# A change to a kernel

A Trainium2 kernel in raw Bass. Each change is traced through the code before it is run; then its result is given, and at the end why.

## The inputs

From the reference program:

~~~python
kernel_name = 'mk_adaln_d2_jaxref_r8_2b1cf7'
~~~

The reference program's inputs, by name, type and shape:

~~~text
L0_attn_query: float32 [4, 1024, 128]
L0_attn_Wq: float32 [128, 128]
L0_attn_bq: float32 [128]
L0_attn_Wk: float32 [128, 128]
L0_attn_bk: float32 [128]
L0_attn_Wv: float32 [128, 128]
L0_attn_bv: float32 [128]
L0_attn_Wo: float32 [128, 128]
L0_attn_bo: float32 [128]
L0_ffn_Wr: float32 [128, 8]
L0_ffn_br: float32 [8]
L0_ffn_W1: float32 [8, 128, 512]
L0_ffn_b1: float32 [8, 512]
L0_ffn_W2: float32 [8, 512, 128]
L0_ffn_b2: float32 [8, 128]
L0_c: float32 [4, 128]
L0_wmod: float32 [128, 768]
L1_attn_Wd_q_w: float32 [128, 64]
L1_attn_Wd_q_b: float32 [64]
L1_attn_Wu_q_w: float32 [64, 128]
L1_attn_Wu_q_b: float32 [128]
L1_attn_Wq_r_w: float32 [64, 128]
L1_attn_Wq_r_b: float32 [128]
L1_attn_Wk_r_w: float32 [128, 128]
L1_attn_Wk_r_b: float32 [128]
L1_attn_Wd_kv_w: float32 [128, 64]
L1_attn_Wd_kv_b: float32 [64]
L1_attn_Wu_k_w: float32 [64, 128]
L1_attn_Wu_k_b: float32 [128]
L1_attn_Wu_v_w: float32 [64, 128]
L1_attn_Wu_v_b: float32 [128]
L1_attn_Wo_w: float32 [128, 128]
L1_attn_Wo_b: float32 [128]
L1_ffn_router_w: float32 [16, 128]
L1_ffn_gate_up_proj: float32 [16, 128, 256]
L1_ffn_down_proj: float32 [16, 128, 128]
L1_ffn_shared_gate_w: float32 [512, 128]
L1_ffn_shared_up_w: float32 [512, 128]
L1_ffn_shared_down_w: float32 [128, 512]
L1_c: float32 [4, 128]
L1_wmod: float32 [128, 768]
~~~

## The kernel

This version passes the check below. Parts that the changes do not touch are left out, as marked.

~~~python
from contextlib import ExitStack
import concourse.bass as bass
import numpy as np
from concourse import mybir
F32, BF16, I32 = mybir.dt.float32, mybir.dt.bfloat16, mybir.dt.int32
ALU = mybir.AluOpType
ACT = mybir.ActivationFunctionType
AX = mybir.AxisListType
P = 128
B, L = 4, 1024
TB = L // P
NT = B * TB
H, HD = 16, 8
# ... lines 14 to 24 left out
INV_SCALE = 1.0 / 12.0
NPART = 6
KROWS = NPART * HD
MROWS = 3
VW = 32
class Link:
    def __init__(self, eng, sem, base=0):
        self.eng, self.sem, self.base, self.n = eng, sem, base, 0
# ... lines 33 to 61 left out
    def sem(self, name):
        self.sems.append(self.nc.alloc_semaphore(self.prefix + name, next(self.numbers)))
        return self.sems[-1]
def wait_apart(eng, sem, value, least=1):
# ... lines 66 to 105 left out
def keep_clock(pe, M, bank, n):
    for _ in range(n):
        pe.matmul(bank[:, 0:P], M.onesb[:], M.onesb[:], start=True, stop=True)
def phase_front(nc, D, M):
    at = turn_order()
    with Names(nc, "fr_") as n:
# ... lines 112 to 131 left out
        hT, hT2 = n.sb("hT", [P, L]), n.sb("hT2", [P, L])
        eq, rq, phiq = [v[:].rearrange("p c t -> p (c t)").bitcast(F32) for v in M.Q]
        ek, phik = [v[:].rearrange("p c t -> p (c t)").bitcast(F32).rearrange("p (t e) -> p t e", e=P) for v in M.K[:2]]
# ... lines 135 to 140 left out
        ctx, ctxT = n.sb("ctx", [P, TB, P]), n.sb("ctxT", [P, L])
        wog, bog = n.sb("wog", [P, B, P]), n.sb("bog", [P, B, P])
        half = [slice(0, 4), slice(4, 8)]
        cols = [slice(0, 512), slice(512, 1024)]
# ... lines 145 to 160 left out
        def tiles_of(b):
            return slice(b * TB, (b + 1) * TB)
        def mod_parts(u):
            return u // 2, ((0, 512), (512, 6 * P))[u % 2]
        with nc.Block() as block:
            @block.sync
            def _(sp):
# ... lines 168 to 185 left out
                for b in range(B):
                    sp.wait_ge(h_ready, b + 1)
                    sp.dma_start(M.hrows0[P + b * L:P + (b + 1) * L, :].rearrange("(t p) e -> p t e", p=P),
# ... lines 189 to 191 left out
            def _(pool):
                link = Link(pool, pool_step)
                def first_rstd(b):
                    pool.wait_ge(var_ready, 1 if b == 0 else 2)
                    pool.tensor_tensor(M.rstd[:, tiles_of(b)], M.ln_v[:, tiles_of(b)], M.half[:, 0:TB], ALU.pow).then_inc(rstd_ready, 1)
                def second_rstd(b):
# ... lines 198 to 211 left out
                    link(pool.tensor_tensor(r, v, M.half[:, 0:TB], ALU.pow))
# ... lines 213 to 240 left out
            def _(dve):
# ... lines 242 to 304 left out
                def positive_k(b, j):
                    dve.wait_ge(k_act, 2 * b + j + 1)
                    dve.scalar_tensor_tensor(out=phik[:, half[j], :], in0=kvb[:, half[j], 0:P], scalar=0.0, in1=ek[:, half[j], :],
# ... lines 308 to 320 left out
                def second_stats(b, j):
# ... lines 322 to 325 left out
                    elif j == 1:
                        variance(tiles_of(b), ins)
                dve.memset(M.zeros[:], 0.0)
                dve.memset(M.half[:], -0.5)
# ... lines 330 to 336 left out
                variance(slice(0, TB), first_stats(0))
# ... lines 338 to 345 left out
                variance(slice(TB, NT), first_stats(3))
# ... lines 347 to 383 left out
            def _(act):
# ... lines 385 to 388 left out
                def turn_hT(b, j):
# ... lines 390 to 394 left out
                    act.activation(hT[:, cols[j]], ps[:], ACT.Identity, bias=M.modcol[:, 0, 0, b:b + 1],
                                   scale=M.modcol[:, 0, 1, b:b + 1]).then_inc(t_out, 1)
                def turn_hT2(b, j):
# ... lines 398 to 400 left out
                    act.activation(hT2[:, cols[j]], ps[:], ACT.Identity, bias=M.modcol[:, 0, 2, b:b + 1],
                                   scale=M.modcol[:, 0, 3, b:b + 1]).then_inc(t_out, 1)
# ... lines 403 to 410 left out
                def exponent_q(b, j):
# ... lines 412 to 414 left out
                    act.activation(eq[:, cols[j]], psQ[:], ACT.Relu, bias=nbq[:, 0:1], scale=-1.0).then_inc(act_step, 1)
                    act.activation(rq[:, cols[j]], psQ[:], ACT.Relu, bias=M.bq0[:, 0:1])
                    act.wait_ge(act_step, 4 * b + 2 * j + 2)
                    act.activation(eq[:, cols[j]], eq[:, cols[j]], ACT.Exp, scale=-1.0).then_inc(q_act, 1)
                def exponent_k(b, j):
# ... lines 420 to 422 left out
                    act.activation(ek[:, half[j], :], kvb[:, half[j], 0:P], ACT.Relu, scale=-1.0).then_inc(act_step, 1)
                    act.wait_ge(act_step, 4 * b + 2 * j + 1)
                    act.activation(ek[:, half[j], :], ek[:, half[j], :], ACT.Exp, scale=-1.0).then_inc(k_act, 1)
                def normalise2(b):
                    act.wait_ge(rstd_ready, B + b + 1)
                    act.wait_ge(t_mm, at["xT", b, 1] + 1)
                    for i in range(b * TB + 4, (b + 1) * TB):
                        ins = act.activation(M.h[:, i, :], M.x[:, i, :], ACT.Identity, bias=nmr[:, i:i + 1], scale=M.rstd[:, i:i + 1])
                    ins.then_inc(norm2_act, 1)
                act.wait_ge(ld_c, 32)
                act.activation(e[:], cT[:], ACT.Exp, scale=-1.0).then_inc(sig_exp, 1)
# ... lines 434 to 467 left out
            def _(pe):
# ... lines 469 to 473 left out
                def turn(kind, b, j):
                    ps = bank(kind, b, j)
                    for t in range(4):
# ... lines 477 to 481 left out
                        else:
                            if t == 0 and kind == "xT":
                                pe.wait_ge(norm1, 2 * b + j + 1)
                            elif t == 0:
# ... lines 486 to 501 left out
                def keys(b, q):
# ... lines 503 to 506 left out
                    elif k == 0:
# ... lines 508 to 596 left out
class Dispatch:
# ... lines 598 to 668 left out
    def other_lanes(self, act):
# ... lines 670 to 675 left out
        for n, q in enumerate(range(4 - self.others, 4)):
            w = self.ohlo[q].shape[1]
            act.wait_ge(self.apart_ready, w * (n + 1))
            act.activation(self.ohlo[q], self.apart[q % 2][:], ACT.Relu, bias=1.0, scale=-1.0).then_inc(self.lo_act, 1)
# ... lines 680 to 728 left out
def phase_ffn0(nc, D, M):
    E, NS = E0, NS0
    with Names(nc, "f0_") as n:
# ... lines 732 to 753 left out
        ohlo = [M.Q[q][:].rearrange("p c (t j) -> p (c t) j", j=P)[:, h * 8:(h + 1) * 8, :] for q in range(2) for h in range(2)]
# ... lines 755 to 757 left out
        with nc.Block() as block:
            @block.sync
            def _(sp):
# ... lines 761 to 781 left out
            def _(pool):
# ... lines 783 to 785 left out
                for k in range(NS):
                    q = k // GT
                    if k % GT == 0:
# ... lines 789 to 792 left out
                        elif q > WINDOW:
# ... lines 794 to 808 left out
            def _(act):
# ... lines 810 to 813 left out
                act.activation(disp.t1[:], disp.t1[:], ACT.Exp).then_inc(exp_done, 1)
# ... lines 815 to 819 left out
                for k in range(NS + 2):
# ... lines 821 to 824 left out
                    elif k < NS and k % GT == 0:
# ... lines 826 to 829 left out
                    if 2 <= k < NS + 2:
# ... lines 831 to 834 left out
                        act.activation(h1T[j % RING][:], h1[j % RING][:], ACT.Relu).then_inc(h1T_ready, 1)
            @block.vector
            def _(dve):
# ... lines 838 to 882 left out
            def _(pe):
# ... lines 884 to 906 left out
                for k in range(NS + LAG_Y):
# ... lines 908 to 915 left out
                    elif k < NS and k % GT == 0:
                        pe.wait_ge(got[q], 16 * GT)
                        if q <= 2:
                            pe.wait_ge(x0T_ready, GT)
                        else:
                            pe.wait_ge(xT_ready, q - 2)
                        for t in range(GT):
                            mm = pe.transpose(psX[q % 2][:, t * P:(t + 1) * P], row_tile(k + t), M.ident[:])
                        mm.then_inc(x_T, 1)
                    if 1 <= k < NS + 1:
                        j = k - 1
                        if j < GT:
                            pe.wait_ge(x0T_ready, j + 1)
                        elif j % GT == 0:
                            pe.wait_ge(xT_ready, j // GT)
                        if j >= 2:
                            pe.wait_ge(h1_ready, j - 1)
                        elif j == 1:
                            pe.wait_ge(modcol_ready, 1)
                        pe.wait_ge(w1_in[j % RING], 16 * (j // RING + 1))
                        for c in range(FC0):
                            mm = pe.matmul(ps1[j % 2][:, c * P:(c + 1) * P], w1[j % RING][:, c * P:(c + 1) * P], xT[j // GT % 2][:, j % GT, :],
                                           start=True, stop=True)
                        mm.then_inc(mm1_done, 1)
                    if k >= LAG_Y:
                        j = k - LAG_Y
                        pe.wait_ge(h1T_ready, j + 1)
                        if j >= 2:
                            pe.wait_ge(y_ready, j - 1)
                        for c in range(FC0):
                            mm = pe.matmul(psY[j % 2][:, 0:P], h1T[j % RING][:, c, :], M.w20[:, bass.ds(expert[j], 1), c, :],
                                           start=(c == 0), stop=(c == FC0 - 1))
                        mm.then_inc(mm2_done, 1)
def fetch(nc, M, kind, expert, j, E):
    _, values = nc.values_load_multi_w_load_instructions(
        M.expert[0:1, j:j + GT], engines=[kind], min_val=0, max_val=E - 1,
        skip_runtime_bounds_check_because="routing clamps them on chip: counts of experts, at most E - 1")
    for t in range(GT):
        expert[j + t] = values[t]
QUAD = 4
# ... lines 956 to 965 stand in the diff
GROUP_IN = 16 * 5
def clear_heads(eng, M):
    eng.memset(M.mp[:], 0.0)
    for v in M.V:
        eng.memset(v[:, :, VC:VC + VW], 0.0)
def load_group(sp, M, g, a):
    for r in range(2):
        for rows, dst in ((M.qk_rows[0], M.Q[a]), (M.qk_rows[1], M.K[a])):
            src = rows[g * QUAD:(g + 1) * QUAD, :, :].rearrange("(p r) c t -> r c p t", r=2)[r]
            sp.dma_start(dst[64 * r:64 * r + KROWS, :, :], src).then_inc(M.group_in[a], 16)
    sp.dma_start(M.V[a][:, :, 0:VC], M.v_rows[g]).then_inc(M.group_in[a], 16)
def declare_heads(M, n):
    M.Q = [n.sb(f"Q{i}", [P, 2, L], BF16) for i in range(NBUF)]
    M.K = [n.sb(f"K{i}", [P, 2, L], BF16) for i in range(NBUF)]
    M.V = [n.sb(f"V{i}", [P, KC, VC + VW], F32) for i in range(NBUF)]
    M.mx = [n.sb(f"mx{i}", [P, QUAD, 4]) for i in range(2)]
    M.mr = n.sb("mr", [P, QUAD * 4])
    M.mp = n.sb("mp", [P, P // (QUAD * 4), QUAD * 4], BF16)
def score_at(s, j):
    return 1 + s * QUAD + j + min((s + KC - 1 - TURN) // KC, NUNITS - 1)
def turn_at(v):
    return 0 if v == 0 else score_at((v - 1) * KC + TURN, QUAD - 1) + 1
def head_at(s, j):
    return (1, 3, 0, 2)[j] if s + AHEAD < NSTEPS else (1, 0, 3, 2)[j]
def phase_project_attention1(nc, D, M):
    NM, BORROWED = 2 * B, 3
    with Names(nc, "p1_") as n:
        ld, ld_ones, ones_set = n.sem("ld_rope"), n.sem("ld_ones"), n.sem("ones_set")
        dve_step, pool_step, var_ready, rstd_ready = n.sem("dve_step"), n.sem("pool_step"), n.sem("var_ready"), n.sem("rstd_ready")
        gathered = [n.sem(f"gathered{i}") for i in range(NM)]
        xn_ready, xn_T, hT_ready, ct_mm, ct_ready, u_mm = (n.sem("xn_ready"), n.sem("xn_T"), n.sem("hT_ready"), n.sem("ct_mm"),
                                                           n.sem("ct_ready"), n.sem("u_mm"))
        k_mm, v_mm, v_out, bias_mm = n.sem("k_mm"), n.sem("v_mm"), n.sem("v_out"), n.sem("bias_mm")
        bv_ready = n.sem("bv_ready")
        full_ready, part1, rest1, part2, part3 = ([n.sem(f"{x}{q}") for q in "qk"] for x in ("full_ready", "part1_", "rest1_", "part2_", "part3_"))
        qk_stored, v_stored = M.qk_stored, M.v_stored
        ones, nmr, bvs = n.sb("ones", [MROWS, L], BF16), n.sb("nmr", [P, NT]), n.sb("bvs", [P, P])
        late = [M.attn[:, u, :] for u in range(BORROWED, 2 * NGRP)]
        rope, weighed = M.attn[:, BORROWED:BORROWED + 4, :].rearrange("p (a c) t -> p a (c t)", a=2), \
            M.attn[:, BORROWED + 4:BORROWED + 6, :].rearrange("p c (t e) -> p (c t) e", e=P)
        xn = [late[6 + i].rearrange("p (t e) -> p t e", e=P) for i in range(2)]
        hT, ctT, ras, rbs = late[8:10], late[10:12], late[12:14], late[14:16]
        full, rest = M.attn[:, BORROWED + 16:BORROWED + 18, :], M.attn[:, BORROWED + 18:BORROWED + 20, :]
        parts = [[n.sb(f"part{i}", [P, 2, L], BF16)[:] for i in range(3)],
                 [M.attn[:, BORROWED + u:BORROWED + u + 2, :].rearrange("p c t -> p (c t)").bitcast(BF16).rearrange("p (k t) -> p k t", k=2)
                  for u in (20, 22, 24)]]
        VCOLS = TB * H * (HD + 1)
        vout = [n.sb("vout", [P, TB, H, HD + 1])[:],
                M.attn[:, BORROWED + 26:BORROWED + 29, :].rearrange("p c t -> p (c t)")[:, 0:VCOLS].rearrange("p (t h d) -> p t h d", t=TB, h=H)]
        psA = [n.ps(f"psA{i}", [P, L]) for i in range(2)]
        psS = [n.ps(f"psS{i}", [P, 512]) for i in range(3)]
        acc = n.ps("acc", [P, 512])
        psT, psC = psA[1][:, 0:512], psA[1][:, 512:1024]
        psR = [[psA[0][:, 0:512], psA[0][:, 512:1024], acc[:]], [p[:] for p in psS]]
        group_in = M.group_in
        a_mm, a_max, m_split = n.sem("a_mm"), n.sem("a_max"), n.sem("m_split")
# ... lines 1022 to 1030 stand in the diff
        def store(eng, b, qk):
            eng.wait_ge(part3[qk], 2 * b + 2)
            blocks = M.qk_rows[qk][b * H:(b + 1) * H, :, :].rearrange("h (d c) t -> (h d) c t", d=HD)
            for part, c0, step, count in RUNS[qk]:
                eng.dma_start(blocks[:, c0:c0 + step * (count - 1) + 1:step, :],
                              parts[b % 2][part][:, qk, :].unsqueeze(1).to_broadcast([P, count, L])).then_inc(qk_stored[qk][b % 2], 16)
        with nc.Block() as block:
            @block.sync
            def _(sp):
                sp.dma_start(rope, D["rope"]).then_inc(ld, 16)
                sp.wait_ge(ones_set, 1)
                for k in M.K:
                    for r in range(2):
                        for p in range(2):
                            sp.dma_start(k[64 * r + KROWS:64 * r + KROWS + MROWS, p, :], ones[0:MROWS, :]).then_inc(ld_ones, 16)
                sp.wait_ge(ld_ones, 16 * 4 * NBUF)
                for b in range(B):
                    if b == 1:
                        for qk in range(2):
                            sp.wait_ge(qk_stored[qk][0], 16 * STORES[qk])
                        sp.wait_ge(v_stored[0], 16 * 4)
                        for a in range(NBUF):
                            load_group(sp, M, a, a)
                    sp.wait_ge(v_out, 2 * b + 2)
                    for q in range(4):
                        sp.dma_start(M.v_rows[b * 4 + q], vout[b % 2][:, :, 4 * q:4 * q + 4, :].rearrange("p t h c -> p t (h c)")).then_inc(v_stored[b % 2], 16)
                    store(sp, b, 0)
                    store(sp, b, 1)
                def maxima(v):
                    a, half = (v // 2) % NBUF, v % 2
                    sp.wait_ge(s_out, turn_at(v) + 1)
                    if v >= 2:
                        sp.wait_ge(m_in[half], 32 * (v // 2))
                    sp.dma_start(M.m_rows[half], mT[:]).then_inc(m_stored, 16)
                    sp.wait_ge(m_stored, 16 * (v + 1))
                    src = M.m_rows[half].rearrange("(c p r t) q -> r c p (t q)", c=MROWS, p=2, r=2)
                    for r in range(2):
                        sp.dma_start(Q[a][64 * r + KROWS:64 * r + KROWS + MROWS, :, half * 512:(half + 1) * 512],
                                     src[r]).then_inc(m_in[half], 16)
                for v in range(NUNITS):
# ... lines 1071 to 1077 left out
                    if v % 2 == 0 and NBUF <= g < NGRP:
                        sp.wait_ge(pv_done, 2 * GSTEPS * (g - NBUF + 1))
                        load_group(sp, M, g, g % NBUF)
                for half in range(2):
                    sp.wait_ge(m_in[half], 32 * (NUNITS // 2))
            @block.gpsimd
            def _(pool):
# ... lines 1085 to 1092 left out
                def rstd(c):
                    tiles = slice(4 * c, 4 * c + 4)
                    pool.wait_ge(var_ready, c + 1)
                    link(pool.tensor_tensor(M.rstd[:, tiles], M.ln_v[:, tiles], M.half[:, tiles], ALU.pow))
                    pool.tensor_tensor(nmr[:, tiles], M.mean[:, tiles], M.rstd[:, tiles], ALU.mult).then_inc(rstd_ready, 1)
                def half(m):
                    j = slice((m % 2) * 512, (m % 2) * 512 + 512)
# ... lines 1100 to 1102 left out
                    pool.wait_ge(full_ready[1], m + 1)
# ... lines 1104 to 1115 left out
                for m in range(NM):
                    if m + 2 < NM:
                        rstd(m + 2)
                    half(m)
                    if m + 4 < NM:
                        gather(m + 4)
                link = Link(pool, at_step)
                for v in range(NUNITS):
                    pool.wait_ge(a_max, 2 * KC * (v + 1))
                    if v >= 1:
                        pool.wait_ge(s_mm, turn_at(v - 1) + 1)
                    m = mx[v % 2][:].rearrange("p h t -> p (h t)")
                    zero = M.zeros[:, 0:QUAD * 4]
# ... lines 1129 to 1134 left out
            def _(dve):
# ... lines 1136 to 1154 left out
                    link(dve.tensor_tensor(v, v, st[:, :, 2], ALU.add))
                    link(dve.tensor_tensor(v, v, st[:, :, 5], ALU.add))
                    dve.tensor_scalar(v, v, 1.0 / P, LN_EPS, ALU.mult, ALU.add).then_inc(var_ready, 1)
                def rotate(m, qk):
                    u, a, s = psR[qk]
                    bu, j = 1 + 3 * qk, slice((m % 2) * 512, (m % 2) * 512 + 512)
                    dve.wait_ge((u_mm, k_mm)[qk], m + 1)
                    dve.scalar_tensor_tensor(out=ras[qk], in0=a, scalar=M.bcol1[:, bu + 1:bu + 2], in1=rope[:, 0, j],
                                             op0=ALU.add, op1=ALU.mult).then_inc(dve_step, 1)
                    link.n += 1
                    link(dve.scalar_tensor_tensor(out=rbs[qk], in0=s, scalar=M.bcol1[:, bu + 2:bu + 3], in1=rope[:, 1, j],
                                                  op0=ALU.add, op1=ALU.mult))
                def whole(m, qk):
                    u, bu = psR[qk][0], 1 + 3 * qk
                    link(dve.tensor_tensor(ras[qk], ras[qk], rbs[qk], ALU.add))
                    if m >= 1:
                        dve.wait_ge(rest1[qk], m)
                        dve.wait_ge(part1[qk], m)
                    dve.scalar_tensor_tensor(out=full[:, qk, :], in0=u, scalar=M.bcol1[:, bu:bu + 1], in1=ras[qk],
                                             op0=ALU.add, op1=ALU.add).then_inc(full_ready[qk], 1)
                for v in vout:
                    dve.memset(v[:, :, :, HD:HD + 1], 1.0)
                dve.memset(ones[:], 1.0).then_inc(ones_set, 1)
                dve.tensor_copy(bvs[:], M.bcol1[:, 7:8].to_broadcast([P, P])).then_inc(bv_ready, 1)
                dve.wait_ge(bias_mm, 1)
                dve.tensor_tensor(M.bo1[:], M.bo1[:], psR[1][0][:, 0:P], ALU.add).then_inc(bv_ready, 1)
                combine(0)
                combine(1)
                dve.wait_ge(ld, 16)
                for m in range(NM):
                    j = slice((m % 2) * 512, (m % 2) * 512 + 512)
                    rotate(m, 0)
                    whole(m, 0)
                    if m + 2 < NM:
                        combine(m + 2)
                    dve.wait_ge(part1[0], m + 1)
                    if m >= 1:
                        dve.wait_ge(part3[0], m)
# ... lines 1193 to 1199 stand in the diff
                        if w == 0 and t == 0 and v >= 2:
                            dve.wait_ge(m_split, v - 1)
                        h, qt = 2 * (w // 4) + t, w % 4
                        dve.tensor_reduce(mx[v % 2][:, h, qt:qt + 1], psA[t][:], AX.X, ALU.max).then_inc(a_max, 1)
            @block.scalar
            def _(act):
                def normalise(m):
                    act.wait_ge(rstd_ready, m + 1)
                    if m >= 2:
                        act.wait_ge(xn_T, m - 1)
                    for t in range(4):
                        i = 4 * m + t
                        ins = act.activation(xn[m % 2][:, t, :], M.x[:, i, :], ACT.Identity, bias=nmr[:, i:i + 1], scale=M.rstd[:, i:i + 1])
                    ins.then_inc(xn_ready, 1)
                def modulated(m):
                    act.wait_ge(xn_T, m + 1)
                    if m >= 2:
                        act.wait_ge(k_mm, m - 1)
                    act.activation(hT[m % 2], psT, ACT.Identity, bias=M.modcol[:, 1, 0, m // 2:m // 2 + 1],
                                   scale=M.modcol[:, 1, 1, m // 2:m // 2 + 1]).then_inc(hT_ready, 1)
                def reduced(m):
                    act.wait_ge(ct_mm, m + 1)
                    act.activation(ctT[m % 2], psT, ACT.Identity, bias=M.bcol1[:, 0:1]).then_inc(ct_ready, 1)
                def values(m):
                    act.wait_ge(v_mm, m + 1)
                    if m % 2 == 0 and m >= 4:
                        act.wait_ge(v_stored[m // 2 % 2], 64 * (m // 4))
                    act.activation(vout[m // 2 % 2][:, 4 * (m % 2):4 * (m % 2) + 4, :, 0:HD], psC.rearrange("p (t h d) -> p t h d", t=4, h=H),
                                   ACT.Copy).then_inc(v_out, 1)
                def split(m, qk):
                    j = slice((m % 2) * 512, (m % 2) * 512 + 512)
                    act.wait_ge(full_ready[qk], m + 1)
                    if m % 2 == 0 and m >= 4:
                        act.wait_ge(qk_stored[qk][m // 2 % 2], 16 * STORES[qk] * (m // 4))
                    act.activation(parts[m // 2 % 2][0][:, qk, j], full[:, qk, :], ACT.Copy).then_inc(part1[qk], 1)
                def second(m, qk):
                    j = slice((m % 2) * 512, (m % 2) * 512 + 512)
                    act.wait_ge(rest1[qk], m + 1)
                    act.activation(parts[m // 2 % 2][1][:, qk, j], rest[:, qk, :], ACT.Copy).then_inc(part2[qk], 1)
                normalise(0)
                modulated(0)
                reduced(0)
                normalise(1)
                for m in range(NM):
                    if m + 1 < NM:
                        modulated(m + 1)
                    values(m)
                    if m + 1 < NM:
                        reduced(m + 1)
                    split(m, 0)
                    second(m, 0)
                    if m + 2 < NM:
                        normalise(m + 2)
                    split(m, 1)
                    second(m, 1)
                def turned(v):
                    k = turn_at(v)
                    act.wait_ge(s_mm, k + 1)
                    if v >= 1:
                        act.wait_ge(m_stored, 16 * v)
                    act.activation(mT[:], psS[k % 3][:].bitcast(BF16)[0:MROWS * QUAD * 4, 0:P], ACT.Copy).then_inc(s_out, 1)
                def evacuate(u):
                    act.wait_ge(pv_done, 2 * KC * (u + 1))
                    if u == BORROWED:
                        for i in range(2):
                            for qk in range(2):
# ... lines 1266 to 1276 stand in the diff
                                       scale=INV_SCALE).then_inc(s_out, 1)
                    if s % KC == 0 and s >= 1:
                        evacuate(s // KC - 1)
                    if s % KC == TURN and s // KC + 1 < NUNITS:
                        turned(s // KC + 1)
                evacuate(NUNITS - 1)
            @block.tensor
            def _(pe):
                def turn(m):
                    pe.wait_ge(xn_ready, m + 1)
                    if m >= 1:
                        pe.wait_ge(ct_ready, m)
                    for t in range(4):
                        mm = pe.transpose(psT[:, t * P:(t + 1) * P], xn[m % 2][:, t, :], M.ident[:])
                    mm.then_inc(xn_T, 1)
                def reduce(m):
                    pe.wait_ge(hT_ready, m + 1)
                    pe.matmul(psT, M.wd1[:], hT[m % 2], start=True, stop=True).then_inc(ct_mm, 1)
                pe.wait_ge(bv_ready, 1)
                pe.matmul(psR[1][0][:, 0:P], bvs[:], M.wo1[:], start=True, stop=True).then_inc(bias_mm, 1)
                pe.wait_ge(var_ready, 1)
                keep_clock(pe, M, psC, 48)
                turn(0)
                keep_clock(pe, M, psC, 12)
                reduce(0)
                keep_clock(pe, M, psC, 10)
                for m in range(NM):
                    ct, h = ctT[m % 2], hT[m % 2]
                    pe.wait_ge(ct_ready, m + 1)
                    if m >= 1:
                        pe.wait_ge(full_ready[0], m)
                    for k in range(3):
                        mm = pe.matmul(psR[0][k], M.wuq1[:, k * P:(k + 1) * P], ct, start=True, stop=True)
                    mm.then_inc(u_mm, 1)
                    if m + 1 < NM:
                        turn(m + 1)
                    if m >= 1:
                        pe.wait_ge(v_out, m)
                    for t in range(4):
                        mm = pe.matmul(psC[:, t * P:(t + 1) * P], ct[:, t * P:(t + 1) * P], M.wukv1[:, P:2 * P], start=True, stop=True)
                    mm.then_inc(v_mm, 1)
                    if m + 1 < NM:
                        reduce(m + 1)
                    if m >= 1:
                        pe.wait_ge(full_ready[1], m)
                    else:
                        pe.wait_ge(bv_ready, 2)
                    pe.matmul(psR[1][0], M.wukv1[:, 0:P], ct, start=True, stop=True)
                    for k in range(2):
                        mm = pe.matmul(psR[1][1 + k], M.wkr1[:, k * P:(k + 1) * P], h, start=True, stop=True)
                    mm.then_inc(k_mm, 1)
                def a_part(s, t, c):
# ... lines 1329 to 1347 stand in the diff
                        pe.wait_ge(s_out, k - 2)
                    pe.wait_ge(m_split, v + 1)
                    pe.transpose(psS[k % 3][:].bitcast(BF16)[:, 0:P], mp[:].rearrange("p c m -> p (c m)"),
                                 M.identb[:]).then_inc(s_mm, 1)
                def scores(s, j):
                    g, half, kc, h, k = s // GSTEPS, (s % GSTEPS) // KC, s % KC, head_at(s, j), score_at(s, j)
                    rows = slice(64 * (h % 2), 64 * (h % 2) + KROWS + MROWS)
                    if kc == 0 and j == 0:
                        pe.wait_ge(m_in[half], (g + 1) * 32)
                    if k >= 3:
                        pe.wait_ge(s_out, k - 2)
# ... lines 1359 to 1367 stand in the diff
                    cols = slice(part * 256, (part + 1) * 256)
                    for h in range(QUAD):
                        mm = pe.matmul(acc[VW * h:VW * (h + 1), cols], V[g % NBUF][:, kc, h * (HD + 1):h * (HD + 1) + VW],
# ... lines 1371 to 1384 stand in the diff
                                a_part(s + AHEAD, t, c)
                            if s < NSTEPS:
                                scores(s, 2 * t + c)
                        if t == 1 and s % KC == TURN and s // KC + 1 < NUNITS:
                            turn(s // KC + 1)
                        if s >= 1:
                            values(s - 1, t)
def phase_output1(nc, D, M):
    with Names(nc, "o1_") as n:
        num_T, ctx_ready, ctx_T, ctxT_ready = n.sem("num_T"), n.sem("ctx_ready"), n.sem("ctx_T"), n.sem("ctxT_ready")
        o_mm, added, wog_ready, pool_step, dve_step = n.sem("o_mm"), n.sem("added"), n.sem("wog_ready"), n.sem("pool_step"), n.sem("dve_step")
        bog_added, stats_ready, rstd_ready = n.sem("bog_added"), n.sem("stats_ready"), n.sem("rstd_ready")
        var_d = n.sb("var_d", [P, TB])
        psN = [n.ps(f"psN{i}", [P, 1024]) for i in range(2)]
        psC = [n.ps(f"psC{i}", [P, 512]) for i in range(2)]
        psO = [n.ps(f"psO{i}", [P, 512]) for i in range(2)]
        NP = NT // 2
        wog, bog = n.sb("wog", [P, B, P]), n.sb("bog", [P, B, P])
        rden = [n.sb(f"rden{i}", [P, 2, H]) for i in range(2)]
        ctx = [n.sb(f"ctx{i}", [P, 2, P]) for i in range(2)]
        ctxT = [n.sb(f"ctxT{i}", [P, 2 * P]) for i in range(2)]
        with nc.Block() as block:
            @block.gpsimd
            def _(pool):
                link = Link(pool, pool_step)
                def rstd(b):
                    tiles = slice(b * TB, (b + 1) * TB)
                    st, v, mean, r = M.stats[:, tiles, :], M.ln_v[:, tiles], M.mean[:, tiles], M.rstd[:, tiles]
                    pool.wait_ge(stats_ready, b + 1)
                    link(pool.tensor_tensor(var_d[:], st[:, :, 1], st[:, :, 4], ALU.subtract))
                    pool.tensor_tensor(mean, st[:, :, 1], st[:, :, 4], ALU.add)
                    link(pool.tensor_tensor(v, var_d[:], var_d[:], ALU.mult))
                    link(pool.tensor_scalar(v, v, P / 4.0, None, ALU.mult))
                    pool.tensor_scalar(mean, mean, -0.5, None, ALU.mult)
                    link(pool.tensor_tensor(v, v, st[:, :, 2], ALU.add))
                    link(pool.tensor_tensor(v, v, st[:, :, 5], ALU.add))
                    link(pool.tensor_scalar(v, v, 1.0 / P, LN_EPS, ALU.mult, ALU.add))
                    link(pool.tensor_tensor(r, v, M.half[:, tiles], ALU.pow))
# ... lines 1423 to 1432 left out
            def _(pe):
                for k in range(NP + 2):
                    if k < NP:
                        if k >= 2:
                            pe.wait_ge(ctx_ready, k - 1)
                        for i in (2 * k, 2 * k + 1):
                            b, half, qt = i // TB, (i % TB) // 4, i % 4
                            for quad in range(4):
                                u = (b * 4 + quad) * 2 + half
                                mm = pe.transpose(psN[k % 2][:, (i % 2) * 512 + quad * P:(i % 2) * 512 + (quad + 1) * P],
                                                  M.attn[:, u, qt * P:(qt + 1) * P], M.ident[:])
# ... lines 1444 to 1467 left out
            def _(act):
                def normalise(i):
                    act.wait_ge(rstd_ready, i // TB + 1)
                    act.activation(M.h[:, i, :], M.x[:, i, :], ACT.Identity, bias=M.nmr[:, i:i + 1], scale=M.rstd[:, i:i + 1])
# ... lines 1472 to 1480 left out
            def _(dve):
# ... lines 1482 to 1511 left out
class Shared:
    def __init__(self, n, M, banks):
        self.M, self.banks = M, banks
        self.g_mm, self.u_mm, self.silu_done = n.sem("g_mm"), n.sem("u_mm"), n.sem("silu_done")
        self.m_ready, self.d_mm, self.scaled, self.x_added = n.sem("m_ready"), n.sem("d_mm"), n.sem("scaled"), n.sem("x_added")
# ... lines 1517 to 1520 left out
        self.t = [n.sb(f"part{i}", [P, 4, P]) for i in range(2)]
# ... lines 1522 to 1527 left out
    def up(self, pe, k):
# ... lines 1529 to 1531 left out
        elif k >= EARLY * FCS + 2:
# ... lines 1533 to 1548 left out
    def gate(self, dve, k):
        c, f = k // FCS, k % FCS
        if c >= 2 and f == 0:
            dve.wait_ge(self.d_mm, c - 1)
# ... lines 1553 to 1559 left out
    def down(self, pe, c):
        if c == 1:
            pe.wait_ge(self.u_out, EARLY * FCS)
        elif c == 2:
            pe.wait_ge(self.scaled, 1)
        elif c >= EARLY + 2:
# ... lines 1566 to 1572 left out
        mm.then_inc(self.d_mm, 1)
    def last_down(self, pe, c):
        pe.wait_ge(self.scaled, c - 1)
        for t in range(4):
# ... lines 1577 to 1583 left out
            if t % 2 == 1:
                mm.then_inc(self.d_mm, 1)
    def last_finish(self, dve, c, half):
        M, tiles = self.M, slice(2 * half, 2 * half + 2)
        dve.wait_ge(self.d_mm, c + 1 + half)
        if half == 0:
            dve.wait_ge(self.x_added, c - 1)
        gb = M.mod[:, 1, c // 2, GB * P:(GB + 1) * P].unsqueeze(1).to_broadcast([P, 2, P])
        dve.tensor_tensor(self.t[c % 2][:, tiles, :], self.banks[7 - half][:, 2 * half * P:(2 * half + 2) * P].rearrange("p (t e) -> p t e", t=2),
                          gb, ALU.mult).then_inc(self.scaled, 1)
        dve.wait_ge(self.scaled, c + 1 + half)
        xh = M.x[:, 4 * c + 2 * half:4 * c + 2 * half + 2, :]
        dve.tensor_tensor(xh, xh, self.t[c % 2][:, tiles, :], ALU.add).then_inc(self.x_added, 1)
    def finish(self, dve, c):
        M = self.M
        dve.wait_ge(self.d_mm, c + 1)
# ... lines 1600 to 1606 left out
def phase_ffn1(nc, D, M):
    E, NS, NC = E1, NS1, 2 * B
    with Names(nc, "f1_") as n:
# ... lines 1610 to 1645 left out
        with nc.Block() as block:
            @block.sync
            def _(sp):
# ... lines 1649 to 1652 left out
                for b in (B - 1, *range(B - 1)):
# ... lines 1654 to 1657 left out
                    sp.dma_start(hrows[P + b * L:P + (b + 1) * L, :].rearrange("(t p) e -> p t e", p=P),
# ... lines 1659 to 1667 left out
                for c in range(NC):
                    rows = D["out"][c // 2].rearrange("(t p) e -> p t e", p=P)
                    for half in range(2 if c == NC - 1 else 1):
                        t0, t1 = (2 * half, 2 * half + 2) if c == NC - 1 else (0, 4)
                        sp.wait_ge(x_steps, c + 1)
                        sp.wait_ge(shared.x_added, c + 1 + half)
                        sp.dma_start(rows[:, 4 * (c % 2) + t0:4 * (c % 2) + t1, :],
# ... lines 1675 to 1677 left out
            def _(pool):
                link = Link(pool, pool_step)
                pool.wait_ge(var_ready, 1)
                last = slice(NT - TB, NT)
                link(pool.tensor_tensor(M.rstd[:, last], M.ln_v[:, last], M.half[:, last], ALU.pow))
                pool.wait_ge(mean_ready, 1)
                pool.tensor_tensor(M.nmr[:, last], M.mean[:, last], M.rstd[:, last], ALU.mult).then_inc(rstd_ready, 1)
                rows = M.h[:, (B - 1) * TB:B * TB, :]
                pool.wait_ge(h_T, 2 * B)
                link(pool.tensor_tensor(rows, rows, M.mod[:, 1, B - 1, CB * P:(CB + 1) * P].unsqueeze(1).to_broadcast([P, TB, P]), ALU.mult))
                link(pool.tensor_tensor(rows, rows, M.mod[:, 1, B - 1, SB * P:(SB + 1) * P].unsqueeze(1).to_broadcast([P, TB, P]), ALU.add))
                pool.wait_ge(gate_ready, 1)
                pool.tensor_tensor(rows, rows, M.gate[:, (B - 1) * TB:B * TB].unsqueeze(2).to_broadcast([P, TB, P]),
# ... lines 1691 to 1716 left out
            def _(act):
                def normalise(b):
                    if b == B - 1:
                        act.wait_ge(rstd_ready, 1)
                    for i in range(b * TB + (SPLIT if b == B - 1 else TB // 2), (b + 1) * TB):
                        ins = act.activation(M.h[:, i, :], M.x[:, i, :], ACT.Identity, bias=M.nmr[:, i:i + 1],
                                             scale=M.rstd[:, i:i + 1])
                    ins.then_inc(norm_act, 1)
                def turned(b):
                    for j in range(2):
                        act.wait_ge(h_T, 2 * b + j + 1)
                        c = (2 * b + j) * 512
                        act.activation(M.hT[:, c:c + 512], psT[j][:], ACT.Identity, bias=M.modcol[:, 1, 2, b:b + 1],
                                       scale=M.modcol[:, 1, 3, b:b + 1]).then_inc(hT_ready, 1)
                def weight_rows(b):
                    act.wait_ge(h_ready, b + 1)
                    for i in range(b * TB, (b + 1) * TB):
                        ins = act.activation(M.h[:, i, :], M.h[:, i, :], ACT.Copy, scale=M.gate[:, i:i + 1])
# ... lines 1735 to 1742 left out
                act.activation(neg[:], neg[:], ACT.Exp).then_inc(exp_done, 1)
# ... lines 1744 to 1767 left out
            def _(dve):
                link = Link(dve, dve_step)
                variance_and_mean(dve, link, M, slice(NT - TB, NT), var_ready, -1.0)
# ... lines 1771 to 1819 left out
                for k in range(NS + LAG_Y + 1):
# ... lines 1821 to 1826 left out
                    elif k < NS and k % GT == 0:
# ... lines 1828 to 1868 left out
                for half in range(2):
                    shared.last_finish(dve, NC - 1, half)
            @block.tensor
            def _(pe):
                def turn(b):
                    for j in range(2):
                        if b == B - 2 and j == 0:
                            pe.wait_ge(norm_dve, 1)
                        elif b == B - 2:
                            pe.wait_ge(norm_act, 1)
                        elif b == B - 1:
# ... lines 1880 to 1919 left out
                for k in range(NS + LAG_Y + 1):
# ... lines 1921 to 1930 left out
                    elif k < NS and k % GT == 0:
# ... lines 1932 to 1937 left out
                    if 1 <= k < NS + 1:
# ... lines 1939 to 1941 left out
                        elif j % GT == 0:
# ... lines 1943 to 1945 left out
                        elif j == 1:
# ... lines 1947 to 1955 left out
                    if LAG_Y <= k < NS + LAG_Y:
# ... lines 1957 to 1960 left out
                        elif j == 0:
                            pe.wait_ge(shared.scaled, 2)
                        elif j == 1:
# ... lines 1964 to 1974 left out
def program(nc, D, out):
    D["out"] = out
    Names.start(nc)
    with Names(nc) as M:
        declare(nc, M)
        with Names(nc) as rows:
            M.h = rows.sb("h", [P, NT, P])
            with Names(nc) as heads:
# ... lines 1983 to 1985 left out
                M.group_in = [M.sem(f"group_in{i}") for i in range(NBUF)]
# ... lines 1987 to 2000 left out
def declare(nc, M):
# ... lines 2002 to 2004 left out
    M.mean, M.rstd, M.half = M.sb("mean", [P, NT]), M.sb("rstd", [P, NT]), M.sb("half", [P, NT])
# ... lines 2006 to 2017 left out
    M.qk_rows = [nc.dram_tensor(f"{x}_rows", [B * H, KROWS, L], BF16).ap() for x in "qk"]
    M.v_rows = nc.dram_tensor("v_rows", [NGRP, P, KC, VC], F32).ap()
    M.m_rows = nc.dram_tensor("m_rows", [2, MROWS * QUAD * 4, P], BF16).ap()
# ... lines 2021 to 2038 left out
def rope_tables():
    ids = np.arange(P // 2, dtype=np.float32)
    theta = (np.float32(10000.0) ** (np.float32(-2.0) * ids)).astype(np.float32) / np.float32(P // 2)
    r = np.arange(L, dtype=np.float32)[:, None] * theta[None, :]
    cos, sin = np.cos(r), np.sin(r)
    both = np.empty((2, P, L), np.float32)
# ... lines 2045 to 2086 left out
def kernel(**inputs):
# ... lines 2088 to 2091 left out
    for name, a in layout(inputs).items():
        arrays[f"in_{name}"] = np.ascontiguousarray(a)
        D[name] = nc.dram_tensor(f"in_{name}", list(a.shape), F32, kind="ExternalInput").ap()
    out = nc.dram_tensor("out_0", [B, L, P], F32, kind="ExternalOutput").ap()
    program(nc, D, out)
    return run_bass_kernel_spmd(nc, [arrays], core_ids=[0]).results[0]["out_0"]
~~~

## The check

Each version is built for the chip and then run in the instruction-level simulator with its race detector on. The run must end, and the outputs must be finite and agree with the reference within bounds. A version can fail by a data race, a semaphore race, a deadlock, NaN or inf, wrong values, a read of memory that it has not written, or a refusal by the build. The simulator fills memory that was never written with NaN and refuses most reads of bytes that still belong to an earlier tile.

## Change 1, to the kernel above

~~~diff
--- before.py
+++ after.py
@@ -956,10 +956,13 @@
 NGRP = B * H // QUAD
 KC = L // P
 GSTEPS = 2 * KC
-AHEAD = 13
+AHEAD = 12
+FAST = KC
+SLOTS = 4
 TURN = 4
 NSTEPS = NGRP * GSTEPS
 NUNITS = NSTEPS // KC
+WIDE0 = NSTEPS - AHEAD + 2
 NBUF = 3
 VC = QUAD * (HD + 1)
 STORES = (3, 4)
@@ -1022,9 +1025,15 @@
         m_stored, m_in = n.sem("m_stored"), [n.sem(f"m_in{i}") for i in range(2)]
         s_mm, s_out, pv_done, acc_out = n.sem("s_mm"), n.sem("s_out"), n.sem("pv_done"), n.sem("acc_out")
         at_step = n.sem("at_step")
+        nk_ready, d_mm, r_ready = n.sem("nk_ready"), n.sem("d_mm"), n.sem("r_ready")
+        w_mm, w_out = n.sem("w_mm"), n.sem("w_out")
         Q, K, V, mp = M.Q, M.K, M.V, M.mp
         pt = [n.sb(f"pt{i}", [P, QUAD, 512]) for i in range(2)]
         mx, mr = M.mx, M.mr
+        nk = pt[0][:, 0, :].bitcast(BF16).rearrange("p (c t) -> p c t", c=2)
+        excess = [pt[1][:, i, :] for i in range(SLOTS)]
+        lower = [psA[0][:, 0:512], psA[1][:, 0:512], psS[0][:], psS[2][:]]
+        upper = [psA[0][:, 512:L], psA[1][:, 512:L], psS[1][:], acc[:]]
         mT = n.sb("mT", [MROWS * QUAD * 4, P], BF16)
         RUNS = (((0, 0, 1, 3), (1, 3, 1, 2), (2, 5, 1, 1)),
                 ((0, 0, 3, 2), (0, 5, 1, 1), (1, 1, 3, 2), (2, 2, 1, 1)))
@@ -1193,7 +1202,16 @@
                     dve.tensor_tensor(rest[:, 0, :], full[:, 0, :], parts[m // 2 % 2][0][:, 0, j], ALU.subtract).then_inc(rest1[0], 1)
                     rotate(m, 1)
                     whole(m, 1)
-                for s in range(NSTEPS):
+                dve.wait_ge(group_in[0], GROUP_IN)
+                dve.tensor_scalar(nk, K[0][:, :, 0:512], -1.0, None, ALU.mult).then_inc(nk_ready, 1)
+                for s in range(FAST):
+                    for t in range(2):
+                        i, h, qt = 2 * s + t, 2 * (s // 4) + t, s % 4
+                        dve.wait_ge(a_mm, i + 1)
+                        dve.wait_ge(r_ready, i + 1)
+                        dve.tensor_tensor_reduce(out=excess[i % SLOTS], in0=lower[i % SLOTS], in1=excess[i % SLOTS], scale=1.0, scalar=-3.0e38,
+                                                 op0=ALU.add, op1=ALU.max, accum_out=mx[0][:, h, qt:qt + 1]).then_inc(a_max, 1)
+                for s in range(FAST, NSTEPS):
                     v, w = s // KC, s % KC
                     for t in range(2):
                         dve.wait_ge(a_mm, 2 * s + t + 1)
@@ -1266,11 +1284,22 @@
                                 act.wait_ge(qk_stored[qk][i], 16 * STORES[qk] * (B // 2))
                             act.wait_ge(v_stored[i], 16 * 4 * (B // 2))
                     act.activation(M.attn[:, u, :], acc[:], ACT.Copy).then_inc(acc_out, 1)
+                def above(i):
+                    act.wait_ge(d_mm, i + 1)
+                    if i >= SLOTS:
+                        act.wait_ge(a_max, i - SLOTS + 1)
+                    act.activation(excess[i % SLOTS], upper[i % SLOTS], ACT.Relu).then_inc(r_ready, 1)
+                for i in range(2 * FAST):
+                    above(i)
                 turned(0)
                 for s in range(NSTEPS):
                     if s >= 2:
                         act.wait_ge(pv_done, 2 * (s - 1))
-                    for j in range(QUAD):
+                    for t in range(2 if s >= WIDE0 else 0):
+                        act.wait_ge(w_mm, 2 * (s - WIDE0) + t + 1)
+                        act.activation(pt[s % 2][:, 2 * t:2 * t + 2, :].rearrange("p h t -> p (h t)"), psA[t][:], ACT.Exp,
+                                       scale=INV_SCALE).then_inc(w_out, 1)
+                    for j in range(0 if s >= WIDE0 else QUAD):
                         k = score_at(s, j)
                         act.wait_ge(s_mm, k + 1)
                         act.activation(pt[s % 2][:, head_at(s, j), :], psS[k % 3][:], ACT.Exp,
@@ -1329,19 +1358,42 @@
                     g, w = s // GSTEPS, s % GSTEPS
                     half, pair, qt = w // KC, (w % KC) // 4, w % 4
                     q0, rows = (half * 4 + qt) * P, slice(64 * t, 64 * t + KROWS)
-                    if w == 0 and t == 0 and c == 0:
+                    if w == 0 and t == 0 and c == 0 and g >= 1:
                         pe.wait_ge(group_in[g % NBUF], (g // NBUF + 1) * GROUP_IN)
-                    if c == 0 and s == 0 and t == 0:
-                        pe.wait_ge(full_ready[0], NM)
-                    elif c == 0 and s == 0:
-                        pe.wait_ge(ct_ready, NM)
-                        pe.wait_ge(v_out, NM)
-                    if c == 0 and s >= 1:
+                    if c == 0:
                         pe.wait_ge(a_max, 2 * (s - 1) + t + 1)
                     mm = pe.matmul(psA[t][:, c * 512:(c + 1) * 512], Q[g % NBUF][rows, pair, q0:q0 + P],
                                    K[g % NBUF][rows, pair, c * 512:(c + 1) * 512], start=True, stop=True)
                     if c == 1:
                         mm.then_inc(a_mm, 1)
+                def first_operands(s, t):
+                    pair, q0, rows = s // 4, (s % 4) * P, slice(64 * t, 64 * t + KROWS)
+                    return Q[0][rows, pair, q0:q0 + P], K[0][rows, pair, 0:512], K[0][rows, pair, 512:L], nk[rows, pair, :]
+                def first_difference(s, t, part):
+                    i = 2 * s + t
+                    q, _, high, minus_low = first_operands(s, t)
+                    if part == 0:
+                        if i >= SLOTS:
+                            pe.wait_ge(r_ready, i - SLOTS + 1)
+                        elif i == 0:
+                            pe.wait_ge(group_in[0], GROUP_IN)
+                            pe.wait_ge(full_ready[0], NM)
+                        elif i == 1:
+                            pe.wait_ge(ct_ready, NM)
+                            pe.wait_ge(v_out, NM)
+                        elif i == 2:
+                            pe.wait_ge(full_ready[1], NM)
+                        pe.matmul(upper[i % SLOTS], q, high, start=True, stop=False)
+                        return
+                    if i == 0:
+                        pe.wait_ge(nk_ready, 1)
+                    pe.matmul(upper[i % SLOTS], q, minus_low, start=False, stop=True).then_inc(d_mm, 1)
+                def first_lower(s, t):
+                    i = 2 * s + t
+                    q, low, _, _ = first_operands(s, t)
+                    if i >= SLOTS:
+                        pe.wait_ge(a_max, i - SLOTS + 1)
+                    pe.matmul(lower[i % SLOTS], q, low, start=True, stop=True).then_inc(a_mm, 1)
                 def turn(v):
                     k = turn_at(v)
                     if k >= 3:
@@ -1359,9 +1411,22 @@
                     pe.matmul(psS[k % 3][:], K[g % NBUF][rows, h // 2, kc * P:(kc + 1) * P],
                               Q[g % NBUF][rows, h // 2, half * 512:(half + 1) * 512],
                               start=True, stop=True).then_inc(s_mm, 1)
+                def wide_scores(s, t):
+                    g, kc, i = s // GSTEPS, s % KC, 2 * (s - WIDE0) + t
+                    if i < 2:
+                        pe.wait_ge(a_max, 2 * NSTEPS)
+                    else:
+                        pe.wait_ge(w_out, i - 1)
+                    for r in range(2):
+                        rows = slice(64 * r, 64 * r + KROWS + MROWS)
+                        mm = pe.matmul(psA[t][:, r * 512:(r + 1) * 512], K[g % NBUF][rows, t, kc * P:(kc + 1) * P],
+                                       Q[g % NBUF][rows, t, 512:L], start=True, stop=True)
+                    mm.then_inc(w_mm, 1)
                 def values(s, part):
                     g, kc = s // GSTEPS, s % KC
-                    if part == 0:
+                    if part == 0 and s >= WIDE0:
+                        pe.wait_ge(w_out, 2 * (s - WIDE0) + 2)
+                    elif part == 0:
                         pe.wait_ge(s_out, score_at(s, QUAD - 1) + 1)
                     if kc == 0 and part == 0 and s >= KC:
                         pe.wait_ge(acc_out, s // KC)
@@ -1371,14 +1436,25 @@
                                        pt[s % 2][:, h, cols], start=(kc == 0 and part == 0), stop=(kc == KC - 1),
                                        tile_position=(0, VW * h), skip_group_check=True)
                     mm.then_inc(pv_done, 1)
-                for s in range(AHEAD):
+                for s in range(FAST):
+                    for part in range(2):
+                        for t in range(2):
+                            first_difference(s, t, part)
+                    for t in range(2):
+                        first_lower(s, t)
+                for s in range(FAST, AHEAD):
                     for t in range(2):
                         a_part(s, t, 0)
                         a_part(s, t, 1)
-                    if s == KC:
-                        pe.wait_ge(full_ready[1], NM)
+                    if s == FAST:
                         turn(0)
                 for s in range(NSTEPS + 1):
+                    if s >= WIDE0:
+                        for t in range(2 if s < NSTEPS else 0):
+                            wide_scores(s, t)
+                        for part in range(2):
+                            values(s - 1, part)
+                        continue
                     for t in range(2):
                         for c in range(2):
                             if s + AHEAD < NSTEPS:
~~~

### Trace

1. Hunks in order.
 - Constants: `AHEAD` 13 to 12, new `FAST`=8, `SLOTS`=4, `WIDE0`. With NGRP = 64/4 = 16, GSTEPS = 16, NSTEPS = 256 and NUNITS = 32, `WIDE0` = 256-12+2 = 246.
 - Names: semaphores `nk_ready`, `d_mm`, `r_ready`, `w_mm`, `w_out`; `nk` over `pt[0]` slot 0; `excess` over `pt[1]`; `lower` and `upper` over the eight banks of psA, psS and acc.
 - Vector: writes `nk`, then 16 fused add-and-max operations into `mx[0]`.
 - Scalar: `above(i)` for 16 tiles; wide exponentials from `psA[t]` for s >= 246.
 - Tensor: `a_part` waits cut; `first_difference`, `first_lower` and `wide_scores` added; `values` waits on `w_out` for wide steps; the main loop takes a separate path for s >= 246.

2. Formula of the fast part: max(low, high) = low + relu(high - low). `first_difference` puts q·high with `start=True`, then q·(-low) with `start=False`, into the same bank. Relu goes to `excess`, and Vector adds `lower` and takes the maximum. Columns 0:512 pair with 512:1024, so the maximum over the row is right. `nk` is 512 fp32 = 1024 bf16 = [2, 512], which fits, and negating bf16 is exact.

3. Banks, first trips. i=0 uses psA[0] low/high and waits `full_ready[0]` at 8. i=1 uses psA[1] (psT, psC) after `ct_ready` and `v_out`. i=2 uses psS[0] and psS[1] after `full_ready[1]`. i=3 uses psS[2] and acc; acc was `psR[0][2]`, already covered by `full_ready[0]`. No tile touches a bank still being read.

4. Ring reuse, i=4: the upper bank waits `r_ready` 1, the lower bank waits `a_max` 1, and `above(4)` waits `a_max` 1 before overwriting `excess[0]`. Vector i=0 needs `a_mm` 1 and `r_ready` 1, both produced in trip s=0. Last trip i=15: upper waits `r_ready` 12, lower waits `a_max` 12. There is no cycle.

5. Does Vector read K[0] before it is complete? It waits `group_in[0]` at 80 = five DMAs. The ones rows landed before SP issued that load, through `sp.wait_ge(ld_ones, 16 * 4 * NBUF)`. Partitions 51-63 and 115-127 get nothing in this phase, while `K[0][:, :, 0:512]` covers them. The front phase viewed `M.K[:2]` as `ek`/`phik` over all partitions, so those bytes were written. Read as bf16, low halves of fp32 can be NaN patterns, and they reach `nk`. No matmul uses those rows, since `rows` stops at 64t+48. What the omitted phases left there is not visible; this is a residual risk.

6. Hand-over to the normal path. `a_part(8,0)` waits `a_max` 15, past i=12, the last user of psA[0]. `a_part(8,1)` waits 16. `turn(0)` writes psS[0] after `m_split` 1, which needs `a_max` 16, which needs `r_ready` 16. So psS[1], psS[2] and acc are drained too. The first exponentials into pt[0] and pt[1] come after the same chain, so `nk` and `excess` are dead by then.

7. `AHEAD`=12: `turn(v)` runs at step 8v-4. Its last input, `a_part(8v+7)`, was issued at step 8v-5. The Pool, Vector and Tensor waits still resolve. The last `a_part` is 255, at s=243. The last turn is v=31 at s=244, below 246, and `turned(31)` is at the same step on Scalar.

8. Wide steps, buffers. s=246 gives i=0,1 and waits `a_max` 512, so psA is free. s=247 gives i=2,3 and waits `w_out` 1, 2. Scalar at s=246 waits `pv_done` 490, so values(244) has finished with pt[0]. `values(245)` uses `s_out`; `values(246)` waits `w_out` 2. At s=256 only values(255) runs, with `w_out` 20 from ten steps. Head order: columns r*512 hold head 2t+r, and the output is `pt[:, 2 * t:2 * t + 2, :]`. Those agree.

9. Which queries does a wide step read? The line is `Q[g % NBUF][rows, t, 512:L]`, always half 1. For s=246: g = 15, w = 246-240 = 6, so half = 6//8 = 0. The same holds for s=247. Unit 30, steps 240-247, needs columns 0:512. Its last two key chunks are therefore weighed with queries of half 1 and added to acc for half 0. `evacuate(30)` copies that into `M.attn[:, 30, :]`. The values are wrong there for four heads and 512 queries.

10. Are the maximum rows in those columns ready? `rows` is 64r to 64r+51, which includes the three rows that `maxima` fills: `Q[a][64 * r + KROWS:64 * r + KROWS + MROWS, :, half * 512:(half + 1) * 512]`. For v=31, a = 15 % 3 = 0 and half = 1: exactly the bytes read by the wide steps. The old path guards this with `pe.wait_ge(m_in[half], (g + 1) * 32)` inside `scores`, at kc=0, j=0. For half 1 of group 15 that would be at s=248, but s >= 246 never calls `scores`. `wide_scores` waits only on `a_max` or `w_out`.

11. Could another chain order that DMA? `m_in[1]` reaching 512 is awaited by SP only at its end. `turned(31)` waits `m_stored` 496, which is for v=30. PE's last wait on `m_in[1]` was for group 14, at 480. `a_max`, `s_out`, `w_out` and `pv_done` come from compute instructions that do not depend on the final DMAs. The Trainium skill's DMA page states that only the full completion increment shows data landed; no engine feeding PE awaits it here. The DMA write issued after `s_out` of turn 31 (step 244) and the PE read from step 246 on are unordered.

12. Weighing. The missing `m_in[1]` wait is a race in every schedule, whichever side is faster, and the race detector would meet it at the wide matmuls, before outputs are compared. The half-0 error of step 9 is also certain and shows in the values. The stale-row NaN of step 5 is a lesser possibility. The forecast is a data race on Q[0] between the last maxima DMAs and `wide_scores`.

Verdict before the run: it fails with a data race (chance of passing: 3 in 100).

### Result

The version produced NaN or inf.

~~~text
NonfiniteError: K0 has 31 nan elements, 0.023651123046875%
~~~

## Trying a fix

Step 5 found it: 31 of the 128 x 2 x 512 = 131072 elements of `K[0][:, :, 0:512]`, 0.02365%, are NaN, in rows no matmul needs. Negating only the `KROWS` rows suffices. Steps 9 and 10 hold too: `wide_scores` needs its own half's columns and `m_in` wait.

~~~diff
--- before.py
+++ after.py
@@ -1204,5 +1204,7 @@
                     whole(m, 1)
                 dve.wait_ge(group_in[0], GROUP_IN)
-                dve.tensor_scalar(nk, K[0][:, :, 0:512], -1.0, None, ALU.mult).then_inc(nk_ready, 1)
+                for r in range(2):
+                    rows = slice(64 * r, 64 * r + KROWS)
+                    dve.tensor_scalar(nk[rows, :, :], K[0][rows, :, 0:512], -1.0, None, ALU.mult).then_inc(nk_ready, 1)
                 for s in range(FAST):
                     for t in range(2):
@@ -1387,5 +1389,5 @@
                         return
                     if i == 0:
-                        pe.wait_ge(nk_ready, 1)
+                        pe.wait_ge(nk_ready, 2)
                     pe.matmul(upper[i % SLOTS], q, minus_low, start=False, stop=True).then_inc(d_mm, 1)
                 def first_lower(s, t):
@@ -1413,5 +1415,7 @@
                               start=True, stop=True).then_inc(s_mm, 1)
                 def wide_scores(s, t):
-                    g, kc, i = s // GSTEPS, s % KC, 2 * (s - WIDE0) + t
+                    g, half, kc, i = s // GSTEPS, (s % GSTEPS) // KC, s % KC, 2 * (s - WIDE0) + t
+                    if kc == 0 and t == 0:
+                        pe.wait_ge(m_in[half], (g + 1) * 32)
                     if i < 2:
                         pe.wait_ge(a_max, 2 * NSTEPS)
@@ -1421,5 +1425,5 @@
                         rows = slice(64 * r, 64 * r + KROWS + MROWS)
                         mm = pe.matmul(psA[t][:, r * 512:(r + 1) * 512], K[g % NBUF][rows, t, kc * P:(kc + 1) * P],
-                                       Q[g % NBUF][rows, t, 512:L], start=True, stop=True)
+                                       Q[g % NBUF][rows, t, half * 512:(half + 1) * 512], start=True, stop=True)
                     mm.then_inc(w_mm, 1)
                 def values(s, part):
~~~

Vector now reads only partitions 0-47 and 64-111, which the group load fills, and Tensor waits for both increments. Steps 246 and 247 read half 0, whose maxima step 240 already awaited. Step 248 waits for `m_in[1]` at 512, which depends on turn 31, issued at step 244, so no cycle arises. What remains is a fault in the left-out lines or in the new PSUM ring; the printed waits order both uses. Chance of passing: 88 in 100.

The patched version passed the check.

The run confirms that the `K0` fault is gone with only the `KROWS` rows negated. It does not prove the `wide_scores` hunks one by one, and the patched version was not run on a chip. The patch cures the fault and keeps the change. One wait is wider than its first use needs: the first `minus_low` matmul reads rows 0 to 47 but waits for both negations; waiting `i + 1` for i = 0 and 1 would do.

## Why change 1 failed

The deciding rule, from the message, is that a NaN element in a float operand of a VectorE instruction stops the run, whether or not its result is used. Before the change the printed matmuls took only `KROWS` or `KROWS + MROWS` rows of `K[0]` per half, so the padding was not read. That it holds low halves of fp32 results from the front phase is likely, not printed.

For this fault only the checker objects: the matmuls take 48 rows of `nk`, and the exponentials later overwrite `pt[0]`. With the negation alone mended, the chip would still meet the `wide_scores` faults (not run).

The trace in hindsight. Step 5 reached the right line and the right mechanism, then left it as "a residual risk", after noting that "No matmul uses those rows" and that the omitted phases are not visible. The first remark tests whether the output suffers, not whether the checked instruction reads a NaN. The printed code pointed to it: fp32 views of the buffer in the front phase, and a VectorE read across all 128 partitions. Step 12 wrongly ranked the NaN as "a lesser possibility" and forecast the race. It placed the race "before outputs are compared" but did not place it against the `nk` instruction. That instruction runs before `for s in range(FAST)`, while `wide_scores` starts at s = 246.

Steps 9 to 11 recount correctly, but the failing run did not reach those lines. The patched version slices by `half` and waits `m_in[half]` at kc 0, which for half 1 is s = 248.

To carry over. When a new instruction reads rows of a buffer that its loads do not fill, check what those rows hold as the dtype it reads, even if no later instruction uses their results. Then rank faults by where each instruction stands in the program.
